# A change to a kernel

A Trainium2 kernel in raw Bass. Each change is traced through the code before it is run; then its result is given, and at the end why.

## The inputs

From the reference program:

~~~python
kernel_name = 'mk_gnn_preln_d4_gnn_r8_78c9fd'
~~~

The reference program's inputs, by name, type and shape:

~~~text
x: float32 [6250, 64]
src: int32 [206250]
dst: int32 [206250]
edge_type_16: int32 [206250]
edge_type_32: int32 [206250]
edge_weight: float32 [206250]
L1_gnn_beta: float32 [2]
L2_gnn_weight: float32 [16, 64, 64]
L3_gnn_basis: float32 [30, 64, 64]
L3_gnn_coeff: float32 [32, 30]
L3_gnn_self_weight: float32 [64, 64]
L3_gnn_bias: float32 [64]
~~~

## The kernel

This version passes the check below. Parts that the changes do not touch are left out, as marked.

~~~python
import concourse.bass as bass
from concourse import mybir
from contextlib import ExitStack
F32 = mybir.dt.float32
BF16 = mybir.dt.bfloat16
I32 = mybir.dt.int32
ALU = mybir.AluOpType
# ... lines 8 to 17 stand in the diff
FIELDS = 6
PER_BANK = 7
BIG = float(2 ** 100)
# ... lines 21 to 23 left out
class Plan:
    def __init__(self, nodes, edges, rel_a, rel_b, bases):
        self.nodes, self.edges = nodes, edges
        self.rel_a, self.rel_b, self.bases = rel_a, rel_b, bases
        self.blocks = -(-nodes // P)
        self.last = nodes - (self.blocks - 1) * P
# ... lines 30 to 42 left out
        self.items = self.groups * ITEMS
        self.banks = -(-self.blocks // PER_BANK)
        assert self.blocks == self.banks * PER_BANK and self.banks < 8
        assert all((b * 37) >> 8 == b // PER_BANK for b in range(self.blocks))
# ... lines 47 to 54 stand in the diff
    NB, LANES, COLS, NI, NG = pl.blocks, pl.lanes, pl.cols, pl.items, pl.groups
    CH = pl.stage
    FULL = NB - 1 if pl.last < P else NB
    def scratch(name, shape, dt=F32):
        return nc.dram_tensor(name, shape, dt).ap()
    bins_dst = scratch("bins_dst", (P * NI, FIELDS), I32)
    tables = [scratch(f"table{k}", (NB * P, D if k == 0 else ROW)) for k in range(3)]
# ... lines 62 to 67 stand in the diff
            return ctx.enter_context(nc.sbuf_tensor(name, shape, dt))
# ... lines 69 to 78 stand in the diff
        def zcol(k, dt=F32):
            return Z[0:LANES, k * COLS:(k + 1) * COLS].bitcast(dt) if dt != F32 else Z[0:LANES, k * COLS:(k + 1) * COLS]
# ... lines 81 to 95 left out
        pdf = pd[:, 0:NI * FIELDS].bitcast(F32).rearrange("p (n f) -> p n f", f=FIELDS)
# ... lines 97 to 106 left out
        sq = Z[:, o:o + NB * D].rearrange("p (b f) -> p b f", f=D)
        o += NB * ROW
# ... lines 109 to 119 stand in the diff
        WIDE = 512
        CHUNKS = -(-NI // WIDE)
        iota = sb("iota", [P, WIDE])
        iota_b = sb("iota_b", [P, P], BF16)
        lane = sb("lane", [P, 1])
        ident = sb("ident", [P, P])
        ident_b = sb("ident_b", [P, P], BF16)
        before = sb("before", [P, P])
        ones = sb("ones", [P, P])
        ones_b = sb("ones_b", [P, P], BF16)
        zeros = sb("zeros", [P, P])
        neg_big = sb("neg_big", [P, 1])
# ... lines 132 to 143 left out
        guard = sb("guard", [P, 1])
        node_no = sb("node_no", [P, 2])
# ... lines 146 to 171 stand in the diff
        col_b = sb("col_b", [P, NB])
        col_c = sb("col_c", [P, NB])
        h_parts = sb("h_parts", [P, 2, 4 * D], BF16)
        h_rest = sb("h_rest", [P, 2, D])
# ... lines 176 to 183 stand in the diff
        sums_7 = ps[:, 0:pl.banks, 0:PER_BANK * ROW].rearrange("p a (b f) -> p a b f", f=ROW)
        block_ps = pbig.rearrange("p a c -> p (a c)")
# ... lines 186 to 200 left out
        bins_loaded_d = sem("bins_loaded_d")
        x_cleared, x_loaded = sem("x_cleared"), sem("x_loaded")
        extremes_made, extremes_turned, wide_made, guard_spread = sem("extremes_made"), sem("extremes_turned"), sem("wide_made"), sem("guard_spread")
        less_guard, exps_made, tails_made = sem("less_guard"), sem("exps_made"), sem("tails_made")
        high_made, piece_made, piece_used, out_summed = sem("high_made"), sem("piece_made"), sem("piece_used"), sem("out_summed")
# ... lines 206 to 208 left out
        dve_step = sem("dve_step")
        dve_asks_act, act_answers = sem("dve_asks_act"), sem("act_answers")
        table_made, table_stored = sem("table_made"), sem("table_stored")
        units_made, sums_cleared = sem("units_made"), sem("sums_cleared")
# ... lines 213 to 215 left out
        blk_turned, ht_kept = sem("blk_turned"), sem("ht_kept")
        self_made, self_added = sem("self_made"), sem("self_added")
        chunk_made = [sem(f"chunk_made{k}") for k in range(4)]
        chunk_kept = [sem(f"chunk_kept{k}") for k in range(4)]
        chunk_stored = [sem(f"chunk_stored{k}") for k in range(8)]
# ... lines 221 to 230 stand in the diff
            return n + 1 + CREDIT
        EDGE, AGNN, PLAIN = "edge", "agnn", "plain"
        class Pass:
# ... lines 234 to 241 left out
            def gathers(self, at):
                return self.nth * -(-(NG - at.slot) // RING) + at.rnd
# ... lines 244 to 257 stand in the diff
                known = read(base, n) if table is not None and n > 0 else ()
                for i in turns:
                    for off, step in steps:
                        g = i + off
# ... lines 262 to 268 stand in the diff
                for k in range(ring):
                    if table is not None and k % PART == 0:
                        known = read(t * ring + (first + k + wanted), PART)
                    for off, step in steps:
# ... lines 273 to 279 stand in the diff
                edge(rest[i:i + PART])
        PER = [pl.rel_a * D // 512, pl.rel_b * D // 512]
# ... lines 282 to 290 left out
        def copy_piece(eng, copy, k, at, c):
            slot = at.slot * PER[k] + c
# ... lines 293 to 298 stand in the diff
        @block.sync
        def _(sp):
            for s in chunk_stored:
                sp.sem_inc(s, 1)
            for s in chunk_kept:
                sp.sem_inc(s, 2)
            whole = pl.full * COLS
# ... lines 306 to 325 left out
            for part, end in enumerate(pl.ends):
# ... lines 327 to 331 left out
                with sp.Fori(0, end - first) as t:
                    for s in range(2):
                        sp.wait_ge(scattered[s], (t + first) * (16 * CH))
                        stage(t + first, s)
# ... lines 336 to 344 stand in the diff
                    for c in range(PER[k]):
                        slot = at.slot * PER[k] + c
                        sp.wait_ge(chunk_kept[c], CB[k][c] + at.g + 3)
                        sp.dma_start(view[at.g, :, c * 512:(c + 1) * 512], stg[:, slot, :]).then_inc(chunk_stored[slot], 16)
                run_pass(sp, [(0, store)], count=NB, ring=2)
            sp.wait_ge(out_made, 1)
            sp.dma_start(out[0:FULL * P, :].rearrange("(b p) f -> p b f", p=P), x_sb[:, 0:FULL, :]).then_inc(out_stored, 16)
# ... lines 352 to 355 left out
        def _(pool):
# ... lines 357 to 391 left out
            for k, ps_ in enumerate([p_edge] + p_agnn):
                pool.wait_ge(table_stored, 16 * (k + 1))
                gather(ps_)
            for k, ps_ in enumerate(p_plain):
                for slot in range(2 * PER[k]):
                    pool.wait_ge(chunk_stored[slot], 16 * (stores_before(k, slot) + blocks_of(slot // PER[k])) + 1)
# ... lines 398 to 404 stand in the diff
            nc.scalar.activation(paydf[:, :, 3], tmp_c, ACT.Exp, scale=0.5)
            nc.scalar.activation(out_exp, out_w, ACT.Exp).then_inc(exps_made, 1)
            for k in range(8):
                act.wait_ge(relw_made, k + 1)
                nc.scalar.copy(relw_sb[:, k * 512:(k + 1) * 512], pbig[0:pl.rel_b, k % 4, :]).then_inc(relw_kept, 1)
# ... lines 410 to 414 left out
            def work(ps_):
                e, own = ps_.every, ps_.own
# ... lines 417 to 448 stand in the diff
                    act.wait_ge(chunk_made[PER[k] - 1], done(CB[k][-1] + at.g - 2))
                    nc.scalar.copy(ht[:, at.slot, :], p_turn[:, at.slot, :]).then_inc(ht_kept, 1)
# ... lines 451 to 481 left out
            root(col_a[:, :])
            build(1)
# ... lines 484 to 490 stand in the diff
            def link(ins):
                steps[0] += 1
                ins.then_inc(dve_step, 1)
                dve.wait_ge(dve_step, steps[0])
# ... lines 495 to 507 left out
            v.engine_nop().then_inc(tails_made, 1)
            dve.wait_ge(iota_made, 2)
# ... lines 510 to 515 stand in the diff
            v.memset(zeros[:, :], 0.0)
            link(v.memset(neg_big[:, :], -BIG))
# ... lines 518 to 521 left out
            v.reduce_max(extremes[:, 1:2], tmp_c, AX).then_inc(extremes_made, 1)
# ... lines 523 to 621 left out
            for c in range(CHUNKS):
                link(v.tensor_scalar(first_col[:, c:c + 1], p_col[0:NB, 0:1], float(-c * WIDE), None, ALU.add))
                n = min(WIDE, NI - c * WIDE)
                last = v.tensor_scalar(reached[:, c * WIDE:c * WIDE + n], iota[0:NB, 0:n], first_col[:, c:c + 1], None, ALU.is_ge)
            last.then_inc(reached_made, 1)
# ... lines 627 to 630 left out
            link(v.tensor_scalar(place_of, block_ps[32:33, 0:NI], -1.0, 37.0, ALU.add, ALU.mult))
            link(v.tensor_scalar(place_of, place_of, 8, None, ALU.arith_shift_right))
# ... lines 633 to 638 stand in the diff
            link(v.tensor_scalar(tmp_i, src_c, 7, None, ALU.arith_shift_right))
# ... lines 640 to 668 left out
            def agnn_table(k):
# ... lines 670 to 672 left out
                link(v.reciprocal(col_a[:, :], col_a[:, :]))
# ... lines 674 to 683 stand in the diff
                link(v.memset(acc[:, :, :], 0.0))
            def work(ps_):
                e, own = ps_.every, ps_.own
                def items(a, at):
# ... lines 688 to 702 stand in the diff
                    v.tensor_tensor(prod[:, at.two, :, :], rows[:, at.slot, :, 0:D], p_row[:, at.two, :, :],
                                    ALU.mult).then_inc(multiplied, 1)
                def dot_products(at):
                    dve.wait_ge(multiplied, done(ps_.own + at.g))
                    v.reduce_sum(dot[:, at.two, :], prod[:, at.two, :, :], AX).then_inc(dotted, 1)
                def scores(at):
                    dve.wait_ge(dotted, done(ps_.own + at.g))
# ... lines 710 to 717 stand in the diff
                def new_maxima(at):
# ... lines 719 to 752 stand in the diff
                        if j == 0:
                            dve.wait_ge(summed, done(e + at.g))
                            dve.wait_ge(keep_made, done(own + at.g))
# ... lines 756 to 763 stand in the diff
                if ps_.kind == PLAIN:
                    run_pass(dve, [(1, one_hots)])
# ... lines 766 to 775 stand in the diff
                    dve.wait_ge(sums_closed, own // NG + 1)
            def build(k):
                def split(at):
                    n, two = k * NB + at.g, at.slot
                    four = h_parts[:, two, :].rearrange("p (q f) -> p q f", f=D)
                    dve.wait_ge(blk_turned, done(n - 2))
# ... lines 782 to 806 left out
            ask(v.engine_nop())
# ... lines 808 to 813 stand in the diff
            link(v.reciprocal(col_a[:, :], col_a[:, :]))
            link(v.tensor_tensor(by_bank(sq), sums_7[:, :, :, 0:D], by_bank(bc(col_a[:, :])), ALU.mult))
# ... lines 816 to 838 left out
            link(v.tensor_tensor(by_bank(sq), sums_7[:, :, :, 0:D], by_bank(bc(col_a[:, :])), ALU.mult))
# ... lines 840 to 846 stand in the diff
            pe.wait_ge(extremes_made, 1)
            for k in range(2):
                last = mm(p_max[0:1, k * P:(k + 1) * P], extremes[:, k:k + 1], ident[:, :], start=True, stop=True)
            last.then_inc(extremes_turned, 1)
            pe.wait_ge(wide_made, 1)
            mm(p_max[:, 2 * P:2 * P + 1], ones[0:1, :], spread_of[0:1, 0:1], start=True, stop=True).then_inc(guard_spread, 1)
            is_wide = nc.values_load_multi_w_load_instructions(
                wide[0:1, 0:1], engines=[pe.engine], min_val=0, max_val=1,
                skip_runtime_bounds_check_because="the result of a comparison")[1][0]
# ... lines 856 to 875 left out
            for c in range(CHUNKS):
                n = min(WIDE, NI - c * WIDE)
                last = mm(pbig[:, c, 0:n], ones_b[0:NB, :], reached[:, c * WIDE:c * WIDE + n], start=True, stop=True)
# ... lines 879 to 881 left out
            def sum_piece(at):
                pe.wait_ge(piece_made, at.g + 1)
                for c in range(PC):
                    last = mm(p_sum[:, 0:NB], low_hot[:, at.slot, c, :], high_exp[:, at.slot, c, :], start=False, stop=False)
                last.then_inc(piece_used, 1)
            run_pass(pe, [(0, sum_piece)], count=COLS // PC, ring=2)
# ... lines 888 to 917 stand in the diff
                    pe.wait_ge(hot_f_made, done(own + at.g))
                    pe.wait_ge(msg_made, done(ps_.gather + at.g))
                    for j in range(ITEMS):
                        last = mm(p_items[:, j * ROW:(j + 1) * ROW], hot_f[:, at.two, j, :], msg[:, at.two, j, :],
                                  start=True, stop=True)
                    last.then_inc(summed, 1)
                def sums_per_node(at):
                    pe.wait_ge(hot_f_direct, done(own + at.g))
                    if ps_.scaled:
                        pe.wait_ge(msg_made, done(ps_.gather + at.g))
# ... lines 928 to 939 stand in the diff
                    for a in range(pl.banks):
                        mm(ps[:, a, :], zeros[0:1, :], iota[0:1, :], start=True, stop=False)
                    run_pass(pe, [(0, sums_per_node)], places, 0)
                    for a in range(pl.banks):
                        last = mm(ps[:, a, :], zeros[0:1, :], iota[0:1, :], start=False, stop=True)
                    last.then_inc(sums_closed, 1)
            def build(k):
# ... lines 947 to 952 left out
                def product(to, at, col, n):
                    for part, q in enumerate((0, 0, 1)):
                        last = mm(to, ht[:, at.slot, q * P:(q + 1) * P], w_parts[:, part, col:col + n],
                                  start=part == 0, stop=part == 2)
                    return last
                def products(at):
                    pe.wait_ge(ht_kept, done(k * NB + at.g))
                    if k == 1:
                        pe.wait_ge(self_added, done(at.g - 1))
                        product(p_sum[:, 0:D], at, WCOLS - D, D).then_inc(self_made, 1)
                    for c in range(PER[k]):
                        pe.wait_ge(chunk_kept[c], CB[k][c] + at.g + 3 - BANKS[k])
                        product(pbig[:, bank(k, at, c), :], at, first_col_of + c * 512, 512).then_inc(chunk_made[c], 1)
# ... lines 966 to 971 stand in the diff
                pe.wait_ge(units_made, k + 1)
# ... lines 973 to 983 left out
    given = dict(x=x, src=src, dst=dst, type_a=edge_type_16, type_b=edge_type_32, weight=edge_weight,
                 beta=L1_gnn_beta, w_a=L2_gnn_weight, basis=L3_gnn_basis, coeff=L3_gnn_coeff,
                 w_self=L3_gnn_self_weight, bias=L3_gnn_bias)
# ... lines 987 to 996 left out
~~~

## The check

Each version is built for the chip and then run in the instruction-level simulator with its race detector on. The run must end, and the outputs must be finite and agree with the reference within bounds. A version can fail by a data race, a semaphore race, a deadlock, NaN or inf, wrong values, a read of memory that it has not written, or a refusal by the build. The simulator fills memory that was never written with NaN and refuses most reads of bytes that still belong to an earlier tile.

## Change 1, to the kernel above

~~~diff
--- before.py
+++ after.py
@@ -8,10 +8,10 @@
 ACT = mybir.ActivationFunctionType
 AX = mybir.AxisListType.X
 P = 128
-ITEMS = 3
-RING = 12
-PIPE = 6
-PART = 6
+ITEMS = 6
+RING = 6
+LONG = 12
+PART = 3
 CREDIT = 16
 D = 64
 ROW = D + 1
@@ -47,8 +47,10 @@
         assert self.last < P, "a row behind the last node serves the padding"
 class At:
     def __init__(self, rnd, slot, ring=RING):
-        self.rnd, self.slot = rnd, slot
-        self.two, self.three, self.six = slot % 2, slot % 3, slot % PIPE
+        self.turn, self.part = rnd, slot // RING
+        self.rnd = rnd * (ring // RING) + self.part if ring > RING else rnd
+        self.slot = slot % RING
+        self.two, self.three = slot % 2, slot % 3
         self.g = rnd * ring + slot
 def gnn_program(nc, x, src, dst, type_a, type_b, weight, beta, w_a, basis, coeff, w_self, bias, out):
     pl = Plan(x.shape[0], src.shape[0], w_a.shape[0], coeff.shape[0], basis.shape[0])
@@ -62,6 +64,9 @@
     table_a = scratch("table_a", (NB * P * pl.rel_a, D))
     table_b = scratch("table_b", (NB * P * pl.rel_b, D))
     rel_w = scratch("rel_w", (pl.rel_b, D, D))
+    CHUNK = RING * ITEMS * P
+    FULL_TURNS = NI // P
+    locals_ = scratch("locals_", ((FULL_TURNS + 1) * P * P,), BF16)
     ctx = ExitStack()
     with ctx:
         def sb(name, shape, dt=F32):
@@ -69,10 +74,10 @@
         def sem(name):
             return ctx.enter_context(nc.semaphore(name))
         WCOLS = (pl.rel_a + pl.rel_b + 1) * D
-        ZW = max(8 * COLS, 2 * NB * D + NB * ROW + (RING + 2) * ITEMS * ROW + PIPE * ITEMS * P // 2,
+        ZW = max(8 * COLS, 2 * NB * D + NB * ROW + (RING + 2) * ITEMS * ROW,
                  2 * NB * D + WCOLS)
         Z = sb("Z", [P, ZW])
-        pay_d = sb("pay_d", [P, max(COLS * (FIELDS + 1), NB * ROW + max(5 * NB * D // 2, 8 * 512))], I32)
+        pay_d = sb("pay_d", [P, max(COLS * (FIELDS + 1), NB * ROW + max(NB * D + CHUNK, 8 * 512))], I32)
         PC = pl.piece
         weights = sb("weights", [P, max(3 * WCOLS // 2, COLS + 2 * PC * (P + NB))])
         pd = sb("pd", [P, max(NI * FIELDS, 2 * D * D)], I32)
@@ -109,11 +114,22 @@
         rows = Z[:, o:o + RING * ITEMS * ROW].rearrange("p (s j f) -> p s j f", s=RING, j=ITEMS)
         o += RING * ITEMS * ROW
         msg = Z[:, o:o + 2 * ITEMS * ROW].rearrange("p (s j f) -> p s j f", s=2, j=ITEMS)
-        o += 2 * ITEMS * ROW
-        hot = Z[:, o:o + PIPE * ITEMS * P // 2].bitcast(BF16).rearrange("p (s j n) -> p s j n", s=PIPE, j=ITEMS)
+        o = 2 * NB * D
+        hot_32 = Z[:, o:o + 2 * ITEMS * P].rearrange("p (s j e) -> p s j e", s=2, j=ITEMS)
+        o += 2 * ITEMS * P
+        hot_f = Z[:, o:o + 2 * ITEMS * P].rearrange("p (s j n) -> p s j n", s=2, j=ITEMS)
+        assert 4 * ITEMS * P <= NB * ROW
+        pen_t = Z[:, NB * D:NB * D + RING * ITEMS * P // 2].bitcast(BF16).rearrange("p (s c) -> p s c", s=RING)
+        assert RING * ITEMS * P // 2 <= NB * D
         acc = pay_d[:, 0:NB * ROW].bitcast(F32).rearrange("p (b f) -> p b f", f=ROW)
-        unit3 = pay_d[:, NB * ROW:NB * ROW + 3 * NB * D // 2].bitcast(BF16).rearrange("p (k b f) -> p k b f", k=3, f=D)
-        unit = pay_d[:, NB * (ROW + 3 * D // 2):NB * (ROW + 5 * D // 2)].bitcast(F32).rearrange("p (b f) -> p b f", f=D)
+        o = NB * ROW
+        unit = pay_d[:, o:o + NB * D].bitcast(F32).rearrange("p (b f) -> p b f", f=D)
+        o += NB * D
+        local_row = pay_d[:, o:o + CHUNK].bitcast(BF16).rearrange("p (s c) -> p s c", s=2)
+        o = 3 * ITEMS * P
+        hot_d = pay_d[:, 0:o].bitcast(F32).rearrange("p (s j n) -> p s j n", s=3, j=ITEMS)
+        msg_d = pay_d[:, o:o + 3 * ITEMS * ROW].bitcast(F32).rearrange("p (s j f) -> p s j f", s=3, j=ITEMS)
+        assert o <= NB * ROW and o + 3 * ITEMS * ROW <= NB * (ROW + D)
         stg = pay_d[:, NB * ROW:NB * ROW + 8 * 512].bitcast(F32).rearrange("p (s c) -> p s c", s=8)
         w_f32 = Z[:, 2 * NB * D:2 * NB * D + WCOLS]
         w_parts = weights[:, 0:3 * WCOLS // 2].bitcast(BF16).rearrange("p (k c) -> p k c", k=3)
@@ -146,26 +162,26 @@
         cand = sb("cand", [P, P])
         node_max = sb("node_max", [P, P])
         block_max = sb("block_max", [P, 1])
-        item_rows = sb("item_rows", [33, NI], I32)
-        block_of, place_of = item_rows[0:1, :], item_rows[32:33, :]
-        blocks, places = (block_of, NB - 1), (place_of, (pl.banks - 1) * 512 + (PER_BANK - 1) * ROW)
+        block_of, place_of = Z[0:1, COLS:COLS + NI].bitcast(I32), Z[32:33, COLS:COLS + NI].bitcast(I32)
+        packs = sb("packs", [33, NI // 2], I32)
+        blocks, places = (packs[0:1, 0:NI // 3], ITEMS // 3), (packs[32:33, 0:NI // 2], ITEMS // 2)
         fresh = sb("fresh", [P, NI])
         idx = sb("idx", [P, RING, ITEMS], I32)
-        hot_f = sb("hot_f", [P, 2, ITEMS, P])
-        hot_t = sb("hot_t", [P, PIPE, ITEMS, P], BF16)
-        pen_t = sb("pen_t", [P, 3, ITEMS * P], BF16)
+        hot_t = sb("hot_t", [P, RING, ITEMS, P], BF16)
+        local_t = hot_t.rearrange("p s j e -> p (s j e)")[:, 0:(FULL_TURNS + 1) * P].rearrange("p (c l) -> p c l", l=P)
+        less_ident_b = sb("less_ident_b", [P, P], BF16)
+        less_lane = sb("less_lane", [P, 1])
         score = sb("score", [P, 3, ITEMS])
         score_b = sb("score_b", [P, 2, ITEMS], BF16)
         prod = sb("prod", [P, 2, ITEMS, D])
         dot = sb("dot", [P, 2, ITEMS])
         gmax = sb("gmax", [P, 2, ITEMS])
-        run = sb("run", [P, RING * ITEMS])
-        new_max = sb("new_max", [P, 2, ITEMS], BF16)
+        run = sb("run", [P, RING * ITEMS], BF16)
         rise = sb("rise", [P, 3, ITEMS])
-        keep = sb("keep", [P, PIPE, ITEMS])
+        fall = sb("fall", [P, 2, ITEMS])
+        keep = sb("keep", [P, RING, ITEMS])
         reached = hot_t[0:NB, :, :, :].rearrange("p s j n -> p (s j n)")
         shifted = sb("shifted", [P, 2, ITEMS])
-        expd = sb("expd", [P, 2, ITEMS])
         run_max = sb("run_max", [P, NB])
         out_sum = sb("out_sum", [P, NB])
         col_a = sb("col_a", [P, NB])
@@ -176,8 +192,8 @@
         ht = sb("ht", [P, 2, 2 * P], BF16)
         ps = ctx.enter_context(nc.psum_tensor("ps", [P, 8, 512], F32))
         pbig, prow, p_max, p_sum = ps[:, 0:4, :], ps[:, 4:6, :], ps[:, 6, :], ps[:, 7, :]
-        p_v = pbig[:, 2:4, :]
-        p_t = pbig[:, 0:2, 0:256].bitcast(BF16)
+        p_v = pbig.rearrange("p (s a) c -> p s a c", s=2)
+        HALF = ITEMS // 2
         p_row = prow[:, :, 0:ITEMS * D].rearrange("p s (j f) -> p s j f", j=ITEMS)
         p_items = p_sum
         node_sums = ps[:, 0:pl.banks, :].rearrange("p a c -> p (a c)")
@@ -221,10 +237,12 @@
         idx_ready = sem("idx_ready")
         gathers_started = sem("gathers_started")
         gathered = [sem(f"gathered{s}") for s in range(RING)]
-        hot_made, turned, hot_t_made, pen_made = sem("hot_made"), sem("turned"), sem("hot_t_made"), sem("pen_made")
+        local_turned, local_kept, local_stored = sem("local_turned"), sem("local_kept"), sem("local_stored")
+        local_loaded = [sem("local_loaded0"), sem("local_loaded1")]
+        hot_t_made, hot_32_made, pen_made, fallen = sem("hot_t_made"), sem("hot_32_made"), sem("pen_made"), sem("fallen")
         hot_f_made, hot_f_direct = sem("hot_f_made"), sem("hot_f_direct")
         dst_rows, multiplied, dotted, scored, scored_b = sem("dst_rows"), sem("multiplied"), sem("dotted"), sem("scored"), sem("scored_b")
-        spread, group_max, max_made, risen, max_kept, scanned = sem("spread"), sem("group_max"), sem("max_made"), sem("risen"), sem("max_kept"), sem("scanned")
+        spread, group_max, max_made, risen = sem("spread"), sem("group_max"), sem("max_made"), sem("risen")
         keep_made, edge_max, shift_made, exp_made = sem("keep_made"), sem("edge_max"), sem("shift_made"), sem("exp_made")
         msg_made, summed, added, part_added = sem("msg_made"), sem("summed"), sem("added"), sem("part_added")
         def done(n):
@@ -244,14 +262,23 @@
         p_edge = Pass(EDGE, 0, 0, 0, 0, tables[0])
         p_agnn = [Pass(AGNN, 1, 1, 0, 0, tables[1]), Pass(AGNN, 2, 2, 1, 0, tables[2])]
         p_plain = [Pass(PLAIN, 3, 3, 1, 4, table_a), Pass(PLAIN, 4, 4, 2, 5, table_b)]
+        def block_at(at, j):
+            three = at.known[j // 3]
+            one = (three & 255, (three >> 8) & 255, three >> 16)[j % 3]
+            return one.with_bounds(min_val=0, max_val=NB - 1)
+        def place_at(at, j):
+            two = at.known[j // 2]
+            one = (two & 4095, two >> 12)[j % 2]
+            return one.with_bounds(min_val=0, max_val=(pl.banks - 1) * 512 + (PER_BANK - 1) * ROW)
         def run_pass(eng, steps, table=None, wanted=0, count=NG, ring=RING):
             low, high = min(o for o, _ in steps), max(o for o, _ in steps)
             first = -low
             rounds = (count - high - first) // ring
             def read(start, n):
+                per = table[1]
                 return nc.values_load_multi_w_load_instructions(
-                    table[0][:, bass.ds(start * ITEMS, n * ITEMS)], engines=[eng.engine], min_val=0, max_val=table[1],
-                    skip_runtime_bounds_check_because="a block's number or its place in PSUM")[1]
+                    table[0][:, bass.ds(start * per, n * per)], engines=[eng.engine], min_val=0, max_val=2 ** 24 - 1,
+                    skip_runtime_bounds_check_because="numbers of blocks or places in PSUM, packed")[1]
             def edge(turns):
                 base = max(turns.start + wanted, 0)
                 n = min(turns.stop - 1 + wanted, count - 1) - base + 1
@@ -262,7 +289,7 @@
                         if 0 <= g < count:
                             at = At(g // ring, g % ring, ring)
                             if table is not None and off == wanted:
-                                at.known = known[(g - base) * ITEMS:(g - base + 1) * ITEMS]
+                                at.known = known[(g - base) * table[1]:(g - base + 1) * table[1]]
                             step(at)
             edge(range(-high, first))
             with eng.Fori(0, rounds) as t:
@@ -273,7 +300,7 @@
                         g = first + k + off
                         at = At(t + g // ring, g % ring, ring)
                         if table is not None and off == wanted:
-                            at.known = known[k % PART * ITEMS:(k % PART + 1) * ITEMS]
+                            at.known = known[k % PART * table[1]:(k % PART + 1) * table[1]]
                         step(at)
             rest = range(first + ring * rounds, count - low)
             for i in range(0, len(rest), PART):
@@ -293,6 +320,9 @@
             eng.wait_ge(chunk_made[c], done(CB[k][c] + at.g))
             eng.wait_ge(chunk_stored[slot], (stores_before(k, slot) + at.rnd) * 16 + 1)
             copy(stg[:, slot, :], pbig[:, bank(k, at, c), :]).then_inc(chunk_kept[c], 1)
+        LOCAL_TURNS = -(-(FULL_TURNS + (NI % P > 0)) // 4)
+        LOCAL_STORES = 16 * (1 + (NI % P > 0))
+        LOADS = [-(-(-(-NG // RING) - s) // 2) for s in range(2)]
         LANE_CUTS = [c for c in ((0, pl.full // 16 * 16), (pl.full // 16 * 16, pl.full)) if c[0] < c[1]]
         EACH = 16 * (len(LANE_CUTS) + (pl.rest > 0))
         block = ctx.enter_context(nc.Block())
@@ -336,9 +366,27 @@
             for s in range(2):
                 sp.wait_ge(scattered[s], pl.stages * 16 * CH)
             sp.dma_start(pd[:, 0:NI * FIELDS], bins_dst.rearrange("(p n) f -> p (n f)", p=P)).then_inc(bins_loaded_d, 16)
+            sp.wait_ge(local_kept, LOCAL_TURNS)
+            sp.dma_start(locals_[0:FULL_TURNS * P * P].rearrange("(c n l) -> n c l", n=P, l=P), local_t[:, 0:FULL_TURNS, :]).then_inc(local_stored, 16)
+            if NI % P:
+                sp.dma_start(locals_[FULL_TURNS * P * P:NI * P].rearrange("(n l) -> n l", l=P),
+                             local_t[0:NI % P, FULL_TURNS, :]).then_inc(local_stored, 16)
+            sp.wait_ge(local_stored, LOCAL_STORES)
+            def chunk(own, c, s, size):
+                sp.wait_ge(pen_made, done(own + (c - 1) * RING - 1))
+                sp.dma_start(local_row[:, s, 0:size], locals_[bass.ds(c * CHUNK, size)].unsqueeze(0).to_broadcast([P, size])).then_inc(local_loaded[s], 16)
             for k in (1, 2):
+                own = p_agnn[k - 1].own
+                sp.wait_ge(pen_made, done(own - 1))
+                for s in range(2):
+                    sp.dma_start(local_row[:, s, :], locals_[s * CHUNK:(s + 1) * CHUNK].unsqueeze(0).to_broadcast([P, CHUNK])).then_inc(local_loaded[s], 16)
                 sp.wait_ge(table_made, k + 1)
                 sp.dma_start(tables[k].rearrange("(b p) f -> p b f", p=P), tab).then_inc(table_stored, 16)
+                with sp.Fori(0, (NG // RING - 2) // 2) as t:
+                    for s in range(2):
+                        chunk(own, t * 2 + 2 + s, s, CHUNK)
+                for c in range(NG // RING // 2 * 2, -(-NG // RING)):
+                    chunk(own, c, c % 2, min(CHUNK, NI * P - c * CHUNK))
             for k, table in enumerate((table_a, table_b)):
                 view = table.rearrange("(b p r) f -> b p (r f)", p=P, b=NB)
                 def store(at):
@@ -398,7 +446,7 @@
                 gather(ps_)
         @block.scalar
         def _(act):
-            for s in (idx_ready, hot_t_made, pen_made, scored_b, keep_made, exp_made, ht_kept, hot_f_made):
+            for s in (idx_ready, hot_t_made, hot_32_made, pen_made, fallen, scored_b, keep_made, exp_made, ht_kept):
                 act.sem_inc(s, CREDIT)
             act.wait_ge(less_guard, 1)
             nc.scalar.activation(paydf[:, :, 2], in_w, ACT.Exp)
@@ -417,32 +465,44 @@
                 def rows_wanted(at):
                     act.wait_ge(gathered[at.slot], ps_.gathers(at) * (16 * ITEMS))
                     nc.scalar.copy(idx[:, at.slot, :], pdi[:, bass.ds(at.g * ITEMS, ITEMS), ps_.column]).then_inc(idx_ready, 1)
-                def turn_kept(at):
-                    act.wait_ge(turned, done(own + at.g))
-                    nc.scalar.copy(hot_t[:, at.six, :, :].rearrange("p j e -> p (j e)"), p_t[:, at.two, 0:ITEMS * P]).then_inc(hot_t_made, 1)
                 def penalty(at):
-                    nc.scalar.activation(pen_t[:, at.three, :], p_t[:, at.two, 0:ITEMS * P], ACT.Identity,
-                                         bias=neg_big[:, 0:1], scale=BIG).then_inc(pen_made, 1)
+                    act.wait_ge(local_loaded[at.part], 16 * (own // NG * LOADS[at.part] + at.turn + 1))
+                    act.wait_ge(spread, done(own + at.g - RING))
+                    nc.scalar.activation(pen_t[:, at.slot, :], local_row[:, at.part, at.slot * ITEMS * P:(at.slot + 1) * ITEMS * P],
+                                         ACT.Abs, bias=less_lane[:, 0:1], scale=BIG).then_inc(pen_made, 1)
+                def narrow_hots(at):
+                    act.wait_ge(pen_made, done(own + at.g))
+                    act.wait_ge(edge_max, done(own + at.g - RING))
+                    nc.scalar.activation(hot_t[:, at.slot, :, :].rearrange("p j e -> p (j e)"), pen_t[:, at.slot, :], ACT.Relu,
+                                         bias=ones[:, 0:1], scale=-1.0 / BIG).then_inc(hot_t_made, 1)
+                def wide_hots(at):
+                    act.wait_ge(dst_rows, done(own + at.g - 2))
+                    nc.scalar.activation(hot_32[:, at.two, :, :].rearrange("p j e -> p (j e)"), pen_t[:, at.slot, :], ACT.Relu,
+                                         bias=ones[:, 0:1], scale=-1.0 / BIG).then_inc(hot_32_made, 1)
                 def exponentials(at):
                     act.wait_ge(shift_made, done(own + at.g))
-                    act.wait_ge(msg_made, done(ps_.gather + at.g - 2))
-                    nc.scalar.activation(expd[:, at.two, :], shifted[:, at.two, :], ACT.Exp).then_inc(exp_made, 1)
+                    act.wait_ge(summed, done(e + at.g - 2))
+                    nc.scalar.activation(msg[:, at.two, :, D], shifted[:, at.two, :], ACT.Exp).then_inc(exp_made, 1)
+                def falls(at):
+                    act.wait_ge(risen, done(own + at.g))
+                    nc.scalar.activation(fall[:, at.two, :], rise[:, at.three, :], ACT.Relu, scale=-1.0).then_inc(fallen, 1)
                 def factors(at):
-                    act.wait_ge(risen, done(own + at.g))
-                    nc.scalar.activation(keep[:, at.six, :], rise[:, at.three, :], ACT.Exp).then_inc(keep_made, 1)
+                    act.wait_ge(fallen, done(own + at.g))
+                    act.wait_ge(added, done(own + at.g - RING))
+                    nc.scalar.activation(keep[:, at.slot, :], fall[:, at.two, :], ACT.Exp, scale=-1.0).then_inc(keep_made, 1)
                 def scores_rounded(at):
                     act.wait_ge(spread, done(own + at.g - 2))
                     act.wait_ge(scored, done(own + at.g))
                     nc.scalar.copy(score_b[:, at.two, :], score[:, at.three, :]).then_inc(scored_b, 1)
-                def hot_widened(at):
-                    act.wait_ge(summed, done(e + at.g - 2))
-                    nc.scalar.copy(hot_f[:, at.two, :, :], hot[:, at.six, :, :]).then_inc(hot_f_made, 1)
                 steps = []
                 if ps_.softmax:
-                    steps += [(1, turn_kept), (-1, exponentials), (1, penalty), (-1, hot_widened),
-                              (0, factors), (1, scores_rounded)]
+                    act.wait_ge(units_made, own // NG + 1)
+                    act.wait_ge(table_stored, 16 * (own // NG + 2))
+                    act.wait_ge(local_stored, LOCAL_STORES)
+                    steps += [(3, penalty), (0, scores_rounded), (3, narrow_hots), (-1, falls), (-1, factors), (-1, exponentials),
+                              (3, wide_hots)]
                 steps += [(RING - 1, rows_wanted)]
-                run_pass(act, steps)
+                run_pass(act, steps, ring=LONG if ps_.softmax else RING)
             def build(k):
                 def turned_kept(at):
                     act.wait_ge(blk_turned, done(k * NB + at.g))
@@ -484,7 +544,7 @@
             work(p_plain[1])
         @block.vector
         def _(dve):
-            for s in (hot_made, hot_f_direct, multiplied, dotted, scored, group_max, max_made, risen, max_kept, scanned,
+            for s in (hot_f_made, hot_f_direct, multiplied, dotted, scored, group_max, max_made, risen,
                       shift_made, msg_made, added, blk_high, blk_less, blk_mid, blk_split, self_added):
                 dve.sem_inc(s, CREDIT)
             steps = [0]
@@ -510,6 +570,8 @@
             v.tensor_scalar(ident[:, :], iota[:, 0:P], lane[:, 0:1], None, ALU.is_equal)
             v.tensor_scalar(ident_b[:, :], iota[:, 0:P], lane[:, 0:1], None, ALU.is_equal)
             v.tensor_scalar(before[:, :], iota[:, 0:P], lane[:, 0:1], None, ALU.is_gt)
+            v.tensor_scalar(less_ident_b[:, :], iota[:, 0:P], lane[:, 0:1], -1.0, ALU.is_equal, ALU.mult)
+            v.tensor_scalar(less_lane[:, :], lane[:, 0:1], -BIG, None, ALU.mult)
             v.tensor_copy(iota_b[:, :], iota[:, 0:P])
             v.memset(ones[:, :], 1.0)
             v.memset(ones_b[:, :], 1.0)
@@ -633,6 +695,11 @@
             link(v.tensor_scalar(place_of, place_of, float(512 - PER_BANK * ROW), float(-ROW), ALU.mult, ALU.add))
             link(v.scalar_tensor_tensor(out=place_of, in0=block_ps[32:33, 0:NI], scalar=float(ROW), in1=place_of,
                                         op0=ALU.mult, op1=ALU.add))
+            by_3 = block_of.rearrange("p (n k) -> p n k", k=3)
+            by_2 = place_of.rearrange("p (n k) -> p n k", k=2)
+            link(v.scalar_tensor_tensor(out=blocks[0], in0=by_3[:, :, 1], scalar=256.0, in1=by_3[:, :, 0], op0=ALU.mult, op1=ALU.add))
+            v.scalar_tensor_tensor(out=places[0], in0=by_2[:, :, 1], scalar=4096.0, in1=by_2[:, :, 0], op0=ALU.mult, op1=ALU.add)
+            link(v.scalar_tensor_tensor(out=blocks[0], in0=by_3[:, :, 2], scalar=65536.0, in1=blocks[0], op0=ALU.mult, op1=ALU.add))
             v.memset(fresh[:, 0:1], -BIG)
             link(v.tensor_scalar(fresh[:, 1:NI], fresh[:, 1:NI], -BIG, None, ALU.mult))
             v.engine_nop().then_inc(blocks_ready, 1)
@@ -674,10 +741,6 @@
                 v.tensor_scalar(tab[:, :, D], col_a[:, :], beta_sb[:, k:k + 1], None, ALU.mult)
                 v.tensor_copy(tab[:, :, 0:D], h_sb[:, :, :]).then_inc(table_made, 1)
                 link(v.tensor_tensor(unit[:, :, :], h_sb[:, :, :], bc(col_a[:, :]), ALU.mult))
-                for part in range(3):
-                    link(v.tensor_copy(unit3[:, part, :, :], unit[:, :, :]))
-                    if part < 2:
-                        link(v.tensor_tensor(unit[:, :, :], unit[:, :, :], unit3[:, part, :, :], ALU.subtract))
                 v.engine_nop().then_inc(units_made, 1)
             def clear_sums():
                 v.memset(run[:, :], -BIG)
@@ -688,15 +751,13 @@
                     return a[:, bass.ds(at.g * ITEMS, ITEMS)]
                 def one_hots(at):
                     nodes = items(ps_.local, at).unsqueeze(2).to_broadcast([P, ITEMS, P])
+                    every = iota[:, 0:P].unsqueeze(1).to_broadcast([P, ITEMS, P])
                     if ps_.softmax:
-                        for j in range(ITEMS):
-                            last = v.tensor_scalar(hot[:, at.six, j, :], iota_b[:, :], ps_.local[:, bass.ds(at.g * ITEMS + j, 1)],
-                                                   None, ALU.is_equal)
-                        last.then_inc(hot_made, 1)
+                        dve.wait_ge(summed, done(e + at.g - 2))
+                        v.tensor_tensor(hot_f[:, at.two, :, :], every, nodes, ALU.is_equal).then_inc(hot_f_made, 1)
                     else:
-                        dve.wait_ge(summed, done(e + at.g - 2))
-                        v.tensor_tensor(hot_f[:, at.two, :, :], iota[:, 0:P].unsqueeze(1).to_broadcast([P, ITEMS, P]),
-                                        nodes, ALU.is_equal).then_inc(hot_f_direct, 1)
+                        dve.wait_ge(summed, done(e + at.g - 3))
+                        v.tensor_tensor(hot_d[:, at.three, :, :], every, nodes, ALU.is_equal).then_inc(hot_f_direct, 1)
                 def multiply(at):
                     dve.wait_ge(gathered[at.slot], (ps_.gathers(at) + 1) * (16 * ITEMS))
                     dve.wait_ge(dst_rows, done(ps_.own + at.g))
@@ -710,8 +771,8 @@
                     v.tensor_tensor(score[:, at.three, :], dot[:, at.two, :], rows[:, at.slot, :, D], ALU.mult).then_inc(scored, 1)
                 def group_maxima(at):
                     dve.wait_ge(spread, done(own + at.g))
-                    v.reduce_max(gmax[:, at.two, :], p_v[:, at.two, 0:ITEMS * P].rearrange("p (j e) -> p j e", j=ITEMS),
-                                 AX).then_inc(group_max, 1)
+                    v.reduce_max(gmax[:, at.two, :].rearrange("p (a j) -> p a j", a=2),
+                                 p_v[:, at.two, :, 0:HALF * P].rearrange("p a (j e) -> p a j e", j=HALF), AX).then_inc(group_max, 1)
                 def run_at(at, k):
                     k = (at.slot * ITEMS + k) % (RING * ITEMS)
                     return run[:, k:k + 1]
@@ -719,34 +780,30 @@
                     o = at.slot * ITEMS
                     dve.wait_ge(group_max, done(own + at.g))
                     v.tensor_tensor_scan(run[:, o:o + ITEMS], items(fresh, at), gmax[:, at.two, :], run_at(at, -1),
-                                         ALU.add, ALU.max).then_inc(scanned, 1)
-                def keep_maxima(at):
+                                         ALU.add, ALU.max).then_inc(max_made, 1)
+                def rises(at):
                     o = at.slot * ITEMS
-                    dve.wait_ge(scanned, done(own + at.g))
-                    v.tensor_copy(new_max[:, at.two, :], run[:, o:o + ITEMS]).then_inc(max_made, 1)
+                    dve.wait_ge(max_made, done(own + at.g))
                     if at.slot == 0:
                         v.tensor_tensor(rise[:, at.three, 0:1], run_at(at, -1), run_at(at, 0), ALU.subtract)
                         v.tensor_tensor(rise[:, at.three, 1:ITEMS], run[:, o:o + ITEMS - 1], run[:, o + 1:o + ITEMS],
-                                        ALU.subtract).then_inc(max_kept, 1)
+                                        ALU.subtract).then_inc(risen, 1)
                     else:
                         v.tensor_tensor(rise[:, at.three, :], run[:, o - 1:o + ITEMS - 1], run[:, o:o + ITEMS],
-                                        ALU.subtract).then_inc(max_kept, 1)
-                def rises(at):
-                    dve.wait_ge(max_kept, done(own + at.g))
-                    v.tensor_tensor(rise[:, at.three, :], rise[:, at.three, :], items(fresh, at), ALU.add).then_inc(risen, 1)
+                                        ALU.subtract).then_inc(risen, 1)
                 def less_maxima(at):
                     dve.wait_ge(edge_max, done(own + at.g))
                     v.tensor_tensor(shifted[:, at.two, :], score[:, at.three, :], p_max[:, 0:ITEMS], ALU.subtract).then_inc(shift_made, 1)
                 def messages(at):
                     if ps_.softmax:
                         dve.wait_ge(exp_made, done(own + at.g))
-                        factor, mass = expd[:, at.two, :], expd[:, at.two, :]
+                        to, factor = msg[:, at.two, :, :], msg[:, at.two, :, D]
                     else:
                         dve.wait_ge(gathered[at.slot], (ps_.gathers(at) + 1) * (16 * ITEMS))
-                        dve.wait_ge(summed, done(e + at.g - 2))
-                        factor, mass = items(pdf[:, :, 3], at), items(pdf[:, :, 2], at)
-                    v.tensor_copy(msg[:, at.two, :, D], mass)
-                    v.tensor_tensor(msg[:, at.two, :, 0:D], rows[:, at.slot, :, 0:D],
+                        dve.wait_ge(summed, done(e + at.g - 3))
+                        to, factor = msg_d[:, at.three, :, :], items(pdf[:, :, 3], at)
+                        v.tensor_copy(to[:, :, D], items(pdf[:, :, 2], at))
+                    v.tensor_tensor(to[:, :, 0:D], rows[:, at.slot, :, 0:D],
                                     factor.unsqueeze(2).to_broadcast([P, ITEMS, D]), ALU.mult).then_inc(msg_made, 1)
                 def sum_of(j):
                     def one_sum(at):
@@ -756,8 +813,8 @@
                             dve.wait_ge(added, done(own + at.g - 1))
                         else:
                             dve.wait_ge(part_added, (own + at.g) * (ITEMS - 1) + j)
-                        of_block = acc[:, bass.ds(at.known[j], 1), :].rearrange("p b f -> p (b f)")
-                        v.scalar_tensor_tensor(out=of_block, in0=of_block, scalar=keep[:, at.six, j:j + 1],
+                        of_block = acc[:, bass.ds(block_at(at, j), 1), :].rearrange("p b f -> p (b f)")
+                        v.scalar_tensor_tensor(out=of_block, in0=of_block, scalar=keep[:, at.slot, j:j + 1],
                                                in1=p_items[:, j * ROW:(j + 1) * ROW], op0=ALU.mult,
                                                op1=ALU.add).then_inc(added if j == ITEMS - 1 else part_added, 1)
                     return one_sum
@@ -766,10 +823,10 @@
                 elif ps_.kind == EDGE:
                     run_pass(dve, [(1, one_hots), (0, messages)])
                 else:
-                    steps = [(-3, sum_of(0)), (-1, less_maxima), (3, one_hots), (-3, sum_of(1)), (0, group_maxima), (1, multiply),
-                             (-3, sum_of(2)), (0, new_maxima), (1, dot_products), (0, keep_maxima), (1, scores), (0, rises),
-                             (-1, messages)]
-                    run_pass(dve, steps, blocks, -3)
+                    dve.wait_ge(table_stored, 16 * (own // NG + 2))
+                    steps = [(0, multiply), (0, dot_products), (0, scores), (-1, group_maxima), (-1, new_maxima), (-1, rises),
+                             (-1, one_hots), (-1, less_maxima)] + [(-2, sum_of(j)) for j in range(ITEMS)] + [(-1, messages)]
+                    run_pass(dve, steps, blocks, -2)
                 if ps_.softmax:
                     dve.wait_ge(added, done(own + NG - 1))
                 else:
@@ -808,6 +865,13 @@
             link(v.reciprocal(col_a[:, :], col_a[:, :]))
             v.tensor_tensor(tab_0, h_sb[:, :, :], bc(col_a[:, :]), ALU.mult).then_inc(table_made, 1)
             dve.wait_ge(bins_loaded_d, 16)
+            for b in range(LOCAL_TURNS):
+                dve.wait_ge(local_turned, b + 1)
+                whole = min(4, FULL_TURNS - 4 * b)
+                last = v.tensor_copy(local_t[:, 4 * b:4 * b + whole, :], p_sum[:, 0:whole * P].rearrange("p (c l) -> p c l", l=P)) if whole else None
+                if NI % P and whole < 4:
+                    last = v.tensor_copy(local_t[0:NI % P, FULL_TURNS, :], p_sum[0:NI % P, whole * P:(whole + 1) * P])
+                last.then_inc(local_kept, 1)
             work(p_edge)
             link(v.tensor_scalar(by_bank(col_a[:, :].unsqueeze(2)), sums_7[:, :, :, D:ROW], 1e-30, None, ALU.max))
             ask(v.engine_nop())
@@ -840,7 +904,7 @@
             v.tensor_tensor(x_sb[:, :, :], x_sb[:, :, :], sq, ALU.add).then_inc(out_made, 1)
         @block.tensor
         def _(pe):
-            for s in (turned, dst_rows, spread, edge_max, summed, blk_turned, self_made, *chunk_made):
+            for s in (dst_rows, spread, edge_max, summed, blk_turned, self_made, *chunk_made):
                 pe.sem_inc(s, CREDIT)
             mm = nc.tensor.matmul
             pe.wait_ge(consts_made, 1)
@@ -888,30 +952,32 @@
             mm(p_sum[:, 0:NB], ones[:, :], zeros[:, 0:NB], start=False, stop=True).then_inc(out_summed, 1)
             def work(ps_):
                 e, own = ps_.every, ps_.own
-                def turned_hots(at):
-                    pe.wait_ge(hot_made, done(own + at.g))
+                def rows_of_destinations(at):
+                    pe.wait_ge(hot_32_made, done(own + at.g))
+                    pe.wait_ge(multiplied, done(own + at.g - 2))
                     for j in range(ITEMS):
-                        last = nc.tensor.transpose(p_t[:, at.two, j * P:(j + 1) * P], hot[:, at.six, j, :], ident_b[:, :])
-                    last.then_inc(turned, 1)
-                def rows_of_destinations(at):
-                    pe.wait_ge(hot_t_made, done(own + at.g))
-                    for j in range(ITEMS):
-                        for part in range(3):
-                            of_block = unit3[:, part, bass.ds(at.known[j], 1), :].rearrange("p b f -> p (b f)")
-                            last = mm(p_row[:, at.two, j, :], hot_t[:, at.six, j, :], of_block, start=part == 0, stop=part == 2)
+                        of_block = unit[:, bass.ds(block_at(at, j), 1), :].rearrange("p b f -> p (b f)")
+                        last = mm(p_row[:, at.two, j, :], hot_32[:, at.two, j, :], of_block, start=True, stop=True)
                     last.then_inc(dst_rows, 1)
                 def spread_scores(at):
+                    pe.wait_ge(pen_made, done(own + at.g))
+                    pe.wait_ge(group_max, done(own + at.g - 2))
                     pe.wait_ge(scored_b, done(own + at.g))
-                    mm(p_v[:, at.two, 0:ITEMS * P], ident_b[:, :], pen_t[:, at.three, :], start=True, stop=False)
-                    for j in range(ITEMS):
-                        last = mm(p_v[:, at.two, j * P:(j + 1) * P], score_b[:, at.two, j:j + 1].to_broadcast([P, P]),
-                                  ident_b[:, :], start=False, stop=j == ITEMS - 1)
+                    for a in range(2):
+                        mm(p_v[:, at.two, a, 0:HALF * P], less_ident_b[:, :], pen_t[:, at.slot, a * HALF * P:(a + 1) * HALF * P],
+                           start=True, stop=False)
+                        for j in range(HALF):
+                            last = mm(p_v[:, at.two, a, j * P:(j + 1) * P],
+                                      score_b[:, at.two, a * HALF + j:a * HALF + j + 1].to_broadcast([P, P]),
+                                      ident_b[:, :], start=False, stop=j == HALF - 1)
                     last.then_inc(spread, 1)
                 def maxima_of_edges(at):
+                    pe.wait_ge(hot_t_made, done(own + at.g))
+                    pe.wait_ge(shift_made, done(own + at.g - 1))
                     pe.wait_ge(max_made, done(own + at.g))
                     for j in range(ITEMS):
-                        last = mm(p_max[:, j:j + 1], hot_t[:, at.six, j, :], new_max[:, at.two, j:j + 1],
-                                  start=True, stop=True)
+                        k = at.slot * ITEMS + j
+                        last = mm(p_max[:, j:j + 1], hot_t[:, at.slot, j, :], run[:, k:k + 1], start=True, stop=True)
                     last.then_inc(edge_max, 1)
                 def sums_per_item(at):
                     pe.wait_ge(added, done(own + at.g - 1))
@@ -928,12 +994,12 @@
                     else:
                         pe.wait_ge(gathered[at.slot], (ps_.gathers(at) + 1) * (16 * ITEMS))
                     for j in range(ITEMS):
-                        given = msg[:, at.two, j, :] if ps_.scaled else rows[:, at.slot, j, :]
-                        last = mm(node_sums[:, bass.ds(at.known[j], ROW)], hot_f[:, at.two, j, :], given, start=False, stop=False)
+                        given = msg_d[:, at.three, j, :] if ps_.scaled else rows[:, at.slot, j, :]
+                        last = mm(node_sums[:, bass.ds(place_at(at, j), ROW)], hot_d[:, at.three, j, :], given, start=False, stop=False)
                     last.then_inc(summed, 1)
                 if ps_.softmax:
-                    run_pass(pe, [(-1, maxima_of_edges), (0, spread_scores), (1, rows_of_destinations),
-                                  (-2, sums_per_item), (2, turned_hots)], blocks, 1)
+                    run_pass(pe, [(-2, sums_per_item), (-1, maxima_of_edges), (0, spread_scores), (2, rows_of_destinations)],
+                             blocks, 2)
                 else:
                     if ps_.kind == PLAIN:
                         pe.wait_ge(ones_set, 1)
@@ -966,6 +1032,13 @@
                 run_pass(pe, [(1, turn_blocks), (0, products)], count=NB, ring=2)
                 for c in range(PER[k]):
                     pe.wait_ge(chunk_kept[c], CB[k][c] + NB + 2)
+            pe.wait_ge(bins_loaded_d, 16)
+            for b in range(LOCAL_TURNS):
+                pe.wait_ge(local_kept, b)
+                for c in range(4 * b, min(4 * b + 4, FULL_TURNS + (NI % P > 0))):
+                    n = min(P, NI - c * P)
+                    last = nc.tensor.transpose(p_sum[0:n, c % 4 * P:(c % 4 + 1) * P], pdf[:, c * P:c * P + n, 1], ident[:, :])
+                last.then_inc(local_turned, 1)
             pe.wait_ge(blocks_ready, 1)
             work(p_edge)
             for k in range(2):
~~~

### Trace

1. Hunks in order.
- Constants: ITEMS 3→6, RING 12→6, PART 3, LONG 12, PIPE gone.
- `At` gains `turn` and `part`.
- DRAM `locals_` is added. The size expressions of Z and `pay_d` are changed.
- `hot_32`, `hot_f` and `pen_t` are overlaid in Z. `local_row`, `hot_d` and `msg_d` are overlaid in `pay_d`.
- `packs` replaces `item_rows`. `run` becomes bf16. `local_t` aliases `hot_t`.
- `p_v` takes banks 0-3 in two pairs.
- Semaphores are replaced, and packed readers `block_at`/`place_at` are added.
- SP stores and reloads locals. ACT builds penalties and hots. DVE is reordered. PE has new transposes, a single fp32 product, and new waits.

2. `At`. With ring 12, slot 8, rnd t: part 1, rnd 2t+1, slot 2, g = 12t+8 = 6(2t+1)+2. These agree. Ring 2 gives part 0. Slot 6 wraps evenly for `two` and `three`.

3. Shapes. `4 * ITEMS * P <= NB * ROW` is 3072 ≤ 65·NB, so NB ≥ 48. With multiples of 7 and fewer than 8 banks, NB = 49 is the only fit. `hot_d` takes 2304 columns and `msg_d` ends at 3474, against 49·129 = 6321. `local_row` starts at 3185+3136 = 6321, clear of `msg_d`. Its two slots of 4608 bf16 fill exactly CHUNK int32 words. Space: `hot_t` grows 4608 B and `prod` 1536 B, while the standalone `hot_f` (3072 B) and `pen_t` (2304 B) disappear and `item_rows` halves. There is no growth.

4. Does `msg_d` collide with `stg`, which begins at 3185? `messages` runs on DVE only for EDGE and softmax; PLAIN runs `[(1, one_hots)]`. `hot_d` ends at 2304, below `stg`. No overlap in time.

5. Packing. Block values are under 49, so b0+256·b1+65536·b2 < 2^24, exact in fp32. The largest place is 6·512+6·65 = 3462 < 4096, also under 2^24. Index lengths are 2 and 3 words per group. PE edge turns -2..1 with wanted 2 read base 0, n 4. In the loop the first read starts at 6t+4, three groups long; the last index is at most NG-1. DVE's first edge has n = 0, and g is -2 and -1, both skipped. The unlinked write of `places[0]` precedes a linked DVE instruction and the nop that raises `blocks_ready`. `block_of` now sits in Z columns most of whose other tenants are in left-out lines; nothing printed contradicts it.

6. Locals. PE transposes `pdf[:, c*P:c*P+n, 1]` to `p_sum[0:n, ...]`, fp32 into fp32. It waits `local_kept >= b`, and DVE waits `local_turned >= b+1`, so bank 7 is never shared. `block_ps` lies in four banks, so NI ≤ 2048 and `local_t` needs at most 17·128 = 2176 of 4608 elements. A remainder after exactly four full turns gives whole = 0 and only the remainder copy, so `last` exists. `locals_` index is item·128+lane, and exactly NI·P values are written. SP waits for all 16 or 32 increments before reading them back. ACT waits `local_stored` before overwriting `hot_t`.

7. Reload. Chunks 0 and 1 load first; the loop covers 2 to 2·(R//2)-1, and the tail covers the rest with a trimmed size. Chunk c waits for penalty of group 6(c-1)-1, the last reader of chunk c-2. ACT waits 16·(pass·LOADS+turn+1), with only one load per parity outstanding. For k=2 the first loads wait `done(NG-1)` of pass one. SP's table store precedes chunk 2, so ACT's wait for `table_stored` is not circular.

8. Penalty arithmetic. BIG·|local-lane| is exact in bf16, since differences are small integers. Negated through `less_ident_b` it is 0 on a match and at most -BIG otherwise. relu(1-pen/BIG) gives exactly 1 or 0. Maxima are either bf16 scores or multiples of BIG, so a bf16 `run` loses nothing. The matmul multiplies finite values by zero, so no NaN arises.

9. Keep without `fresh`. Inside a block run never falls, so exp(-relu(new-prev)) equals the old factor. At a fresh block the factor is between 0 and 1 and multiplies an `acc` block that is still zero. From -BIG to a score it is exp(-BIG) = 0, again on a zero row. The values hold.

10. Overlays in Z. ACT waits `units_made` and `table_stored` 32 (48 in pass two) before `pen_t` and `hot_32`; DVE waits the same table count before `hot_f`. So the table DMA has read `tab`. Is Z[NB*D:2*NB*D] dead then? If it is `h_sb`, it was last read for `unit`; if it is `x_sb`, the result is lost. The defining lines are left out, so this stays a residual risk.

11. Buffer reuse.
- `pen_t`: spread(g-6). `hot_t`: edge_max(g-6). `hot_32`: dst_rows(g-2). `p_v`: group_max(g-2).
- `p_row`: multiplied(g-2). `p_max`: shift_made(g-1). Bank 7: added(g-1). `keep`: added(g-6).
- `msg` column D: summed(g-2) before ACT writes, then exp_made before DVE reads.
- `rise` three: DVE has waited keep_made(g-2). `shifted`: exp_made(g-2) was waited in messages(g-2).
- `run` carry: rises(g-1) waited `max_made`. The VectorE page warns that a same-engine read needs such a wait; it is there.

12. Deadlock, turn i. DVE multiply(i) needs PE turn i-2, which needs hot_32(i), made in ACT turn i-3. DVE group_maxima(i-1) needs scored_b(i-1), from ACT turn i-1. less_maxima(i-1) needs PE turn i, whose sums_per_item(i-2) needs msg_made(i-2) and added(i-3), both from DVE turn i-1. The sums of i-2 need summed from PE turn i and keep from ACT turn i-1. messages(i-1) needs ACT exponentials(i-1), which follow scores_rounded(i) and scored(i), already made earlier in DVE turn i. rows_wanted(i+5) needs only gather i-1. No cycle.

13. Counts. `part_added` is 5 per group plus j, consistent with six items. Credits for `hot_f_made` moved to DVE; `fallen` and `hot_32_made` are credited by ACT. The smallest `done(-6)` is 11, below the credit of 16.

14. Operands. p_v columns are 384 per bank, p_row 384, p_items 390, all under 512. The reduce reads three free dimensions from PSUM as its only tensor input. The bf16 pointer scalar as scan start is readable per the VectorE page. Whether the builder objects to a bf16 scan output the Trainium skill does not say. Abs and Relu are present in every table set, per the ScalarE page.

15. Weighing. No printed line yields a fault. The riskiest new access is the `pen_t`/`hot_32` overlay on Z, closed by the `units_made` and `table_stored` waits apart from the unseen layout. Lesser doubts are the bf16 scan and the placement of `block_of`. The forecast is a pass.

Verdict before the run: it passes the check (chance of passing: 77 in 100).

### Result

The version failed with a data race.

~~~text
PsumBankConflict: PSUM bank conflict (core 0): PE WRITE(ps) and the earlier DVE READ(ps) both use PSUM bank 7, partitions 0-31, and nothing orders them: the earlier instruction is DVE instruction #2338 and engine PE is only synchronized with DVE instructions through #2337.
Prior Instruction I-4112 : DVE TensorCopy wait:S[out_summed]>=1 out=[dt.float32@out_sum_set:[[49, 128], [1, 49]]] in=[dt.float32@ps_set+3584:[[4096, 128], [1, 49]]]  update:S[dve_step]++1
Current Instruction I-7835 :  PE Matmult wait:S[local_kept]>=0 out=[dt.float32@ps_set+3584:[[4096, 128], [1, 128]]] in=[dt.float32@ident_set:[[128, 128], [1, 128]], dt.float32@pd_set+1:[[9972, 128], [6, 128]]] start_tensor_calc=True stop_tensor_calc=True is_transpose=True tile_size=(128, 128) tile_position=(0, 0) 
~~~

## Trying a fix

The message sets a PE transpose writing `p_sum`, PSUM bank 7, against DVE instruction #2338, the copy of 49 columns of that bank into `out_sum`. PE is ordered only through DVE #2337. The transpose is the first of the added `LOCAL_TURNS` loop: its wait prints as `local_kept` >= 0, so `pe.wait_ge(local_kept, b)` orders nothing at b = 0, and `bins_loaded_d` says nothing of that copy. PE raises `out_summed` and may go on to this loop while DVE still reads. A repair can supply a DVE signal raised after the copy. `blocks_ready` likely comes too early, since its nop precedes the source-piece lines. `table_made` reaches 1 with `tab_0`, likely behind the copy, because its `col_a` likely rests on `out_sum`. Later turns already wait for `local_kept`.

~~~diff
--- before.py
+++ after.py
@@ -1034,4 +1034,5 @@
                     pe.wait_ge(chunk_kept[c], CB[k][c] + NB + 2)
             pe.wait_ge(bins_loaded_d, 16)
+            pe.wait_ge(table_made, 1)
             for b in range(LOCAL_TURNS):
                 pe.wait_ge(local_kept, b)
~~~

The wait puts the first transpose behind DVE's `tab_0` instruction and so behind the linked `out_sum` copy. DVE reaches `table_made` 1 before it waits for `local_turned`, so no cycle appears. Its later increments come from DVE after the counted one, so the count is safe. No space is added. The remaining risk is a second fault in what the run never reached: the overlays in Z, the bf16 scan or the locals reload. Chance of passing: 73 in 100.

The patched version passed the check.

The run confirms that the conflict is gone and that the overlays in Z and the bf16 scan, which the forecast doubted, pass the check; the patched version was not run on a chip. The patch cures the fault. That `table_made` follows the copy was a guess at left-out lines, which the pass bears out. The count is reached at `tab_0`, so the first transposes may no longer overlap DVE's work between the copy and that instruction. No part of the change is lost.

## Why change 1 failed

The deciding rule is in the Trainium skill's page on PSUM: two engines must not access one bank and quadrant unordered, even where one of them only reads.

In the earlier kernel the edge pass writes banks 0 to 6. Bank 7 is next written by `sums_per_item`, behind `hot_f_made` and `msg_made`. There `msg_made` comes from DVE work queued behind the copy.

On a chip an overlap raises `PSUM_COLLISION` and corrupts reads. The long load before the transpose may usually hide it, but no printed line guarantees that (not run).

The trace in hindsight. Step 6 went wrong: "It waits `local_kept >= b`, and DVE waits `local_turned >= b+1`, so bank 7 is never shared." That handshake orders only the new transposes and copies among themselves, and the bank's previous user was never sought. The printed line `mm(p_sum[:, 0:NB], ...).then_inc(out_summed, 1)` shows that bank 7 held a result for another engine. Step 11 listed bank 7 only for `added(g-1)`. Step 15 was wrong in "No printed line yields a fault": the printed `pe.wait_ge(local_kept, b)` gives the first transpose no order behind the use of bank 7 that `out_summed` announces.

The remainder case in step 6, a last batch with `whole` = 0, does arise at this size. The row of 9972 words gives NI = 1662, since the other term of the size is 2·64·64 = 8192. That is 12 full turns and 126 left: the fourth batch, after three whole ones, copies only the remainder. The conclusion there stands, and the patched version passed with it.

To carry over. When a change adds writes to a PSUM bank already in use, find the last accesses to that bank by other engines, reads and writes alike, before the first new write, and evaluate the first trip's wait with its real number: a wait for 0 orders nothing.
